# A change to a kernel

A Trainium2 kernel in Tile. Each change is traced through the code before it is run; then its result is given, and at the end why.

## The inputs

From the reference program:

~~~python
kernel_name = 'mk_macaron_d1_jaxref_r4_a65c74'
~~~

The reference program's inputs, by name, type and shape:

~~~text
L0_attn_x: float32 [8, 1024, 256]
L0_attn_gamma_h: float32 [256]
L0_attn_wq_h: float32 [256, 512]
L0_attn_wkv_h: float32 [256, 1024]
L0_attn_wo_h: float32 [512, 256]
L0_attn_ln_g: float32 [256]
L0_attn_ln_b: float32 [256]
L0_attn_wqkv_l: float32 [256, 1536]
L0_attn_wo_l: float32 [512, 256]
L0_attn_rt_q: float32 [256]
L0_attn_rt_kv: float32 [256]
L0_ffn_router_w: float32 [256, 8]
L0_ffn_router_b: float32 [8]
L0_ffn_W1: float32 [8, 256, 128]
L0_ffn_b1: float32 [8, 128]
L0_ffn_W2: float32 [8, 128, 256]
L0_ffn_b2: float32 [8, 256]
~~~

## The kernel

This version passes the check below. Parts that the changes do not touch are left out, as marked.

~~~python
from contextlib import ExitStack
import concourse.bass as bass
import concourse.tile as tile
from concourse import mybir
from concourse.bass import ts
from concourse.masks import make_identity
from concourse._compat import with_exitstack
F32 = mybir.dt.float32
F32R = mybir.dt.float32r
BF16 = mybir.dt.bfloat16
I32 = mybir.dt.int32
AF = mybir.ActivationFunctionType
ALU = mybir.AluOpType
AX = mybir.AxisListType
PSUM = bass.MemoryType.PSUM
DRAM = bass.MemoryType.DRAM
SP = mybir.EngineType.SP
SYNC = mybir.DependencyInfo(mybir.DependencyClass.Sync, mybir.DependencyReason.DATA)
P = 128
B, N, D = 8, 1024, 256
NT = N // P
KD = D // P
E, FE = 8, 128
H, DH, W = 8, 64, 64
INNER = H * DH
NP_ = H // 2
NSEL = 256
HALF = 512
NB = 2 * NT + E - 1
EPS = 1e-5
NEG = -3.0e38
@with_exitstack
def macaron(
    ctx: ExitStack,
    tc: tile.TileContext,
# ... lines 36 to 51 left out
):
    nc = tc.nc
    ve, ac, po, pe = nc.vector, nc.scalar, nc.gpsimd, nc.tensor
    cons = ctx.enter_context(tc.tile_pool(name="cons", bufs=1))
    dram = ctx.enter_context(tc.tile_pool(name="dram", bufs=1, space=DRAM))
    def const(shape, name, dt=F32):
        return cons.tile(shape, dt, tag=name, name=name)
    def load(pool, src, name):
        t = pool.tile(list(src.shape), F32, tag=name, name=name)
        nc.scalar.dma_start(out=t, in_=src)
        return t
# ... lines 63 to 65 left out
    ident = const([P, P], "ident")
# ... lines 67 to 69 left out
    before = const([P, P], "before", BF16)
# ... lines 71 to 75 left out
    after = const([P, P], "after", BF16)
# ... lines 77 to 88 left out
    )
    def iota(shape, name, pattern, base, chan, dt=F32):
        t = const(shape, name, dt)
        po.iota(
            t, pattern=pattern, base=base, channel_multiplier=chan,
            allow_small_or_imprecise_dtypes=True,
        )
        return t
# ... lines 97 to 105 left out
    x1d = [dram.tile([N, D + 1], F32, tag=f"x1d{b}", name=f"x1d{b}") for b in range(B)]
    hrd = [dram.tile([N, D], F32, tag=f"hrd{b}", name=f"hrd{b}") for b in range(B)]
    xg = [dram.tile([NB * P, D], F32, tag=f"xg{i}", name=f"xg{i}") for i in range(2)]
    yg = [dram.tile([NB * P, D], F32, tag=f"yg{i}", name=f"yg{i}") for i in range(2)]
    b2hl = const([2 * E, D], "b2hl", F32R)
    mv2 = const([P, B, NT, 2], "mv2")
    rs2 = const([P, B, NT], "rs2")
    def split(dst_hi, dst_lo, src):
        ve.tensor_copy(dst_hi, src)
        ve.tensor_tensor(dst_lo, src, dst_hi, op=ALU.subtract)
    with tc.tile_pool(name="init", bufs=1) as ip:
        zero = ip.tile([P, 4, D], F32, tag="zero", name="zero")
        po.memset(zero, 0.0)
        for g in xg:
            for b in range(0, NB, 4):
                n = min(4, NB - b)
                nc.sync.dma_start(
                    out=g[b * P : (b + n) * P, :].rearrange("(t p) d -> p t d", p=P),
                    in_=zero[:, :n, :],
                )
        b2_sb = ip.tile([2 * E, D], F32, tag="b2_sb", name="b2_sb")
        for i in range(2):
            nc.scalar.dma_start(out=b2_sb[i * E : (i + 1) * E, :], in_=b2)
        b2h = ip.tile([2 * E, D], F32R, tag="b2h", name="b2h")
        b2l = ip.tile([2 * E, D], F32R, tag="b2l", name="b2l")
        split(b2h, b2l, b2_sb)
        nc.sync.dma_start(out=b2hl.bitcast(F32)[:E, :], in_=b2h.bitcast(F32)[:E, :])
        nc.sync.dma_start(out=b2hl.bitcast(F32)[E:, :], in_=b2l.bitcast(F32)[E:, :])
    def stats(pool, src, mv, rstd, n):
        st = pool.tile([P, NT, 6], F32, tag="st", name=f"st_{n}", bufs=2)
        vs = pool.tile([P, NT], F32, tag="vs", name=f"vs_{n}", bufs=2)
        for t in range(NT):
            ve.bn_stats(st[:, t, :], src[:, t, :])
            ve.bn_aggr(mv[:, t, :], st[:, t, :])
        ve.tensor_scalar_add(vs, mv[:, :, 1], EPS)
        po.tensor_tensor(rstd, vs, mhalf, op=ALU.pow)
    def normalise(dst, src, mv, rstd, t):
        ve.tensor_scalar(
            dst, src, mv[:, t, 0:1], rstd[:, t : t + 1], op0=ALU.subtract, op1=ALU.mult
        )
    def small(pool, shape, name, n, dt=F32, bufs=1):
        return pool.tile(shape, dt, tag=name, name=f"{name}_{n}", bufs=bufs)
    def ffn(sp, pp, h, par, n):
        def bank(name):
            return pp.tile([P, HALF], F32, tag="f", name=f"{name}_{n}")
        mv = small(sp, [P, NT, 2], "mv", n, bufs=2)
        rstd = small(sp, [P, NT], "rstd", n, bufs=2)
        stats(sp, h, mv, rstd, n)
        y = small(sp, [P, NT, D], "y", n)
        for t in range(NT):
            normalise(y[:, t, :], h[:, t, :], mv, rstd, t)
        lg = small(sp, [P, NT, E], "lg", n)
        for hf in range(2):
            yT = small(sp, [P, KD, HALF], "yT", f"{n}_{hf}")
            for k in range(KD):
                pt = bank(f"pt{hf}{k}")
                for i in range(4):
                    pe.transpose(pt[:, ts(i, P)], y[:, 4 * hf + i, ts(k, P)], ident)
                ac.copy(yT[:, k, :], pt)
            pl = bank(f"pl{hf}")
            for i in range(4):
                for k in range(KD):
# ... lines 168 to 176 left out
            )
        def over_e(a):
            return a.unsqueeze(2).to_broadcast([P, NT, E])
        oh = small(sp, [P, 2, NT, E], "oh", n)
# ... lines 181 to 190 left out
            ve.tensor_tensor(key, cur, over_e(top[:, k, :]), op=ALU.is_equal)
            ve.tensor_tensor(
                key, key, first.unsqueeze(1).to_broadcast([P, NT, E]), op=ALU.mult
            )
            ve.tensor_reduce(kmx, key, axis=AX.X, op=ALU.max)
            ve.tensor_tensor(oh[:, k], key, over_e(kmx), op=ALU.is_equal)
        gt = small(sp, [P, 2, NT], "gt", n)
        rr = small(sp, [P, NT], "rr", n)
        ve.tensor_tensor(rr, top[:, 1, :], top[:, 0, :], op=ALU.subtract)
        ac.activation(rr, rr, AF.Exp)
        den = small(sp, [P, NT], "den", n)
        ve.tensor_scalar(den, rr, 1.0, 2.0, op0=ALU.add, op1=ALU.mult)
        ve.reciprocal(gt[:, 0, :], den)
        ve.tensor_tensor(gt[:, 1, :], gt[:, 0, :], rr, op=ALU.mult)
        mask = small(sp, [P, NT, E], "mask", n, BF16)
        ve.tensor_tensor(mask, oh[:, 0], oh[:, 1], op=ALU.add)
        pc = bank("pc")[:, : (NT + 1) * E].rearrange("p (t e) -> p t e", e=E)
        pe.matmul(pc[:, :NT, :], before, mask, start=True, stop=False, skip_group_check=True)
        for t in range(NT):
            pe.matmul(
                pc[:, t + 1 :, :], ones,
                mask[:, t : t + 1, :].to_broadcast([P, NT - t, E]),
# ... lines 213 to 229 left out
            op0=ALU.mult, op1=ALU.add,
        )
        for k in range(2):
            ve.tensor_tensor(oh[:, k], oh[:, k], pos, op=ALU.mult)
        sl = small(sp, [P, 2, NT], "sl", n)
        ve.tensor_reduce(sl, oh, axis=AX.X, op=ALU.add)
        slot = small(sp, [P, 2, NT], "slot", n, I32, bufs=2)
        ve.tensor_copy(slot, sl)
        ve.tensor_tensor(nb, nb, off, op=ALU.add)
        ebc = small(sp, [1, NB, E], "ebc", n)
        ve.tensor_tensor(
            ebc, blk[0:1].unsqueeze(2).to_broadcast([1, NB, E]),
            nb[0:1].unsqueeze(1).to_broadcast([1, NB, E]), op=ALU.is_ge,
        )
        ebf = small(sp, [1, NB], "ebf", n)
        ve.tensor_reduce(ebf, ebc, axis=AX.X, op=ALU.add)
        eb = small(sp, [1, NB], "eb", n, I32, bufs=2)
        ve.tensor_scalar_min(eb, ebf, float(E - 1))
        ends = small(sp, [P, 2, 2, E], "ends", n)
        for i in range(2):
# ... lines 250 to 260 left out
        hotb = small(sp, [2 * E, NB], "hotb", n, F32R, bufs=2)
        ve.scalar_tensor_tensor(
            hotb, blk[: 2 * E], col[:, 0:1], hotf, op0=ALU.is_ge, op1=ALU.mult
        )
        scat = []
        for t in range(NT):
            for k in range(2):
                i = po.indirect_dma_start(
                    out=xg[par][:, :],
                    out_offset=bass.IndirectOffsetOnAxis(ap=slot[:, k, t : t + 1], axis=0),
                    in_=y[:, t, :],
                    in_offset=None,
                ).ins
                if scat:
                    tc.declare_no_dep(i, group=f"scat_{n}", reason="slots are distinct")
                tc.add_to_no_dep_group(f"scat_{n}", i)
                scat.append(i)
        def weights(src, q0, nq, width):
            t = small(sp, [P, 4, KD * FE + 1], "rec", f"{n}_{q0}_{width}", bufs=3)
            for i in range(nq):
                e = nc.values_load(
                    eb[0:1, q0 + i : q0 + i + 1], engines=(SP,), min_val=0, max_val=E - 1,
                    skip_runtime_bounds_check_because="at most E - 1",
                )
                nc.sync.dma_start(
                    out=t[:, i, :width],
                    in_=src[bass.ds(e, 1)].rearrange("a p c -> p (a c)"),
                )
            return t
        def slots(d, q0, nq):
            return d[q0 * P : (q0 + nq) * P, :].rearrange("(t p) d -> p t d", p=P)
        act = small(sp, [P, NB, P], "act", n)
        for q0 in range(0, NB, 4):
            nq = min(4, NB - q0)
            xr = small(sp, [P, 4, D], "xr", f"{n}_{q0}", bufs=2)
            ld = nc.sync.dma_start(out=xr[:, :nq, :], in_=slots(xg[par], q0, nq)).ins
            for i in scat:
                tc.add_manual_dep(ld, i.name, SYNC, reason="rows in their slots")
            r1 = weights(wrec1, q0, nq, KD * FE + 1)
            ph = bank(f"ph{q0}").rearrange("p (i f) -> p i f", i=4)
            for i0 in range(0, nq, 2):
                ni = min(2, nq - i0)
                pt = bank(f"px{q0}{i0}").rearrange("p (i k s) -> p i k s", i=2, k=KD)
                xT = small(sp, [P, 2, KD, P], "xT", f"{n}_{q0}_{i0}", bufs=2)
                for i in range(ni):
                    for k in range(KD):
                        pe.transpose(pt[:, i, k, :], xr[:, i0 + i, ts(k, P)], ident)
                ac.copy(xT[:, :ni], pt[:, :ni])
                for i in range(ni):
                    for k in range(KD):
                        pe.matmul(
                            ph[:, i0 + i, :], r1[:, i0 + i, ts(k, FE)], xT[:, i, k, :],
                            start=(k == 0), stop=(k == KD - 1),
                        )
# ... lines 315 to 319 left out
        for q0 in range(0, NB, 4):
            nq = min(4, NB - q0)
            r2 = weights(wrec2, q0, nq, D)
            for i0 in range(0, nq, 2):
                ni = min(2, nq - i0)
                py = bank(f"py{q0}{i0}").rearrange("p (i d) -> p i d", i=2)
                for i in range(ni):
                    b = q0 + i0 + i
                    pe.matmul(
                        py[:, i, :], act[:, b, :], r2[:, i0 + i, :D], start=True, stop=False
                    )
                    pe.matmul(
                        py[:, i, :], hotb[:, b : b + 1].to_broadcast([2 * E, P]), b2hl,
                        start=False, stop=True,
                    )
                yr = small(sp, [P, 2, D], "yr", f"{n}_{q0}_{i0}", bufs=2)
                ac.copy(yr[:, :ni, :], py[:, :ni, :])
                nc.sync.dma_start(out=slots(yg[par], q0 + i0, ni), in_=yr[:, :ni, :])
        for t in range(NT):
            for k in range(2):
                r = small(sp, [P, D], "row", f"{n}_{t}_{k}", bufs=4)
                po.indirect_dma_start(
                    out=r,
                    out_offset=None,
                    in_=yg[par][:, :],
                    in_offset=bass.IndirectOffsetOnAxis(ap=slot[:, k, t : t + 1], axis=0),
                )
                ve.scalar_tensor_tensor(
                    h[:, t, :], r, gt[:, k, t : t + 1], h[:, t, :],
                    op0=ALU.mult, op1=ALU.add,
                )
    def softmax(sp, sim, width, a, n):
        m = sim.shape[1]
        nmax = small(sp, [P, 2], "nmax", n, bufs=3)[:, :m]
        ve.tensor_reduce(nmax, sim, axis=AX.X, op=ALU.max, negate=True)
        asum = small(sp, [P, 2], "asum", n, bufs=3)[:, :m]
        for i in range(m):
            ac.activation(
                a[:, i, :width], sim[:, i, :], AF.Exp, bias=nmax[:, i : i + 1],
                accum_out=asum[:, i : i + 1],
            )
        ve.reciprocal(asum, asum)
        po.tensor_tensor(
            a[:, :, :width], a[:, :, :width],
            asum.unsqueeze(2).to_broadcast([P, m, width]), op=ALU.mult,
        )
    def halves(dst_hi, dst_lo, src):
        ac.copy(dst_hi, src)
        ve.tensor_tensor(dst_lo, src, dst_hi, op=ALU.subtract)
    def fold(sp, dst, pav, width, n):
        tmp = small(sp, [DH, HALF], "tmp", n, bufs=2)
        ac.copy(tmp[:, :width], pav[DH:P, :width])
        ve.tensor_tensor(dst, pav[0:DH, :width], tmp[:, :width], op=ALU.add)
    def heavy(sp, pp, wts, sc, b):
        n = f"h{b}"
        wq_sb, wkv_sb, woh_sb, gam16 = wts
        def bank(name):
            return pp.tile([P, HALF], F32, tag="g", name=f"{name}_{n}")
        ps = bank("ps")
        pe.transpose(ps[: 2 * NT, :P], sc.rearrange("p r t -> p (r t)"), ident)
        scT = small(sp, [2 * NT, P], "scT", n)
        ac.copy(scT, ps[: 2 * NT, :P])
        sd = dram.tile([2 * NT, P], F32, tag="sd", name=f"sd_{n}", bufs=2)
        nc.sync.dma_start(out=sd, in_=scT)
        rows = small(sp, [P, 2, N], "rows", n)
        nc.sync.dma_start(
            out=rows.rearrange("p r i -> p (r i)"),
            in_=sd.rearrange("a b -> (a b)").partition_broadcast(P),
        )
        prk = bank("prk")[:, : 2 * NT].rearrange("p (r t) -> p r t", r=2)
        ve.memset(prk, 0.0)
        for r in range(2):
# ... lines 392 to 419 left out
        for r in range(2):
            for t in range(NT):
                hot = small(sp, [P, NSEL], "hot", f"{n}_{r}_{t}", BF16, bufs=3)
                ve.tensor_scalar(hot, iota_s, rank[:, r, t : t + 1], None, op0=ALU.is_equal)
                for jc in range(2):
                    pe.matmul(
                        pid[:, r, jc, :], hot[:, ts(jc, P)], tok[:, t, :],
                        start=False, stop=False, skip_group_check=True,
                    )
        idf = small(sp, [P, 2, 2], "idf", n)
        ve.tensor_reduce(idf, pid, axis=AX.X, op=ALU.add)
        idx = small(sp, [P, 2, 2], "idx", n, I32, bufs=2)
        ve.tensor_copy(idx, idf)
        zT = small(sp, [P, 2, KD, NSEL], "zT", n)
        for r in range(2):
            pz = bank(f"pz{r}").rearrange("p (k j) -> p k j", k=KD)
            for jc in range(2):
                xs = small(sp, [P, D + 1], "xs", f"{n}_{r}_{jc}", bufs=4)
                po.indirect_dma_start(
                    out=xs,
                    out_offset=None,
                    in_=x1d[b][:, :],
                    in_offset=bass.IndirectOffsetOnAxis(ap=idx[:, r, jc : jc + 1], axis=0),
                )
                xn = small(sp, [P, D], "xn", f"{n}_{r}_{jc}", bufs=2)
                ve.tensor_scalar_mul(xn, xs[:, :D], xs[:, D : D + 1])
                for k in range(KD):
                    pe.transpose(pz[:, k, ts(jc, P)], xn[:, ts(k, P)], ident)
            for k in range(KD):
                ve.tensor_scalar_mul(zT[:, r, k, :], pz[:, k, :], gam16[:, k : k + 1])
# ... lines 450 to 465 left out
        for jc in range(2):
            pv = bank(f"pv{jc}")
            for k in range(KD):
                pe.matmul(
                    pv, zT[:, 1, k, ts(jc, P)], wkv_sb[:, k, INNER:],
                    start=(k == 0), stop=(k == KD - 1),
                )
            halves(
                hv[:, jc, :, :DH], hv[:, jc, :, DH:], pv.rearrange("p (h d) -> p h d", h=H)
            )
        hoT = small(sp, [P, NP_, NSEL], "hoT", n)
        for p in range(NP_):
            for j in range(2):
                m = f"{n}_{p}_{j}"
                r = slice(j * DH, (j + 1) * DH)
                sim = pp.tile([P, 2, NSEL], F32, tag="sim", name=f"sim_{m}")
                for qt in range(2):
                    pe.matmul(
                        sim[:, qt, :], hq[r, p, ts(qt, P)], hk[r, p, :], start=True, stop=True
                    )
                a = small(sp, [P, 2, NSEL], "a", m, bufs=2)
                softmax(sp, sim, NSEL, a, m)
                pa = pp.tile([P, 2, NSEL], F32, tag="pa", name=f"pa_{m}")
                for kc in range(2):
                    for qt in range(2):
                        pe.transpose(pa[:, kc, ts(qt, P)], a[:, qt, ts(kc, P)], ident)
                ah = small(sp, [P, 2, NSEL], "ah", m, F32R, bufs=2)
                al = small(sp, [P, 2, NSEL], "al", m, F32R, bufs=2)
                halves(ah, al, pa)
                pav = bank(f"pav{p}{j}")[:, :NSEL]
                i = 0
                for kc in range(2):
                    for half in (ah, al):
                        pe.matmul(
                            pav, hv[:, kc, 2 * p + j, :], half[:, kc, :],
                            start=(i == 0), stop=(i == 3),
                        )
                        i += 1
                fold(sp, hoT[r, p, :], pav, NSEL, m)
        for qt in range(2):
            pho = bank(f"pho{qt}")
            for p in range(NP_):
                pe.matmul(
                    pho[:, :D], hoT[:, p, ts(qt, P)], woh_sb[:, p, :],
                    start=(p == 0), stop=(p == NP_ - 1),
                )
            ho = small(sp, [P, D], "ho", f"{n}_{qt}", bufs=2)
            ac.copy(ho, pho[:, :D])
            po.indirect_dma_start(
                out=hrd[b][:, :],
                out_offset=bass.IndirectOffsetOnAxis(ap=idx[:, 0, qt : qt + 1], axis=0),
                in_=ho,
                in_offset=None,
                compute_op=ALU.add,
            )
    def tiles(d):
        return d.rearrange("(t p) d -> p t d", p=P)
    def pass1(ctx):
        wp = ctx.enter_context(tc.tile_pool(name="w1", bufs=1))
        hp = ctx.enter_context(tc.tile_pool(name="h1", bufs=2))
        sp = ctx.enter_context(tc.tile_pool(name="s1", bufs=1))
        pf = ctx.enter_context(tc.tile_pool(name="pf1", bufs=2, space=PSUM))
        pp = ctx.enter_context(tc.tile_pool(name="pp1", bufs=2, space=PSUM))
        def load_h(b):
            h = hp.tile([P, NT, D], F32, tag="h", name=f"h{b}")
            nc.sync.dma_start(out=h, in_=tiles(x[b]))
            return h
        h_next = load_h(0)
        rt_sb = wp.tile([P, 2, D], F32, tag="rt_sb", name="rt_sb")
        nc.scalar.dma_start(out=rt_sb, in_=rt.partition_broadcast(P))
        gam16 = load(wp, gamma_h, "gam")
        ve.tensor_scalar_mul(gam16, gam16, D**0.5)
        wts = (load(wp, wq_h, "wq"), load(wp, wkv_h, "wkv"), load(wp, wo_h, "woh"), gam16)
        for b in range(B):
            h = h_next
            if b + 1 < B:
                h_next = load_h(b + 1)
            ffn(sp, pf, h, b % 2, f"f{b}")
            nc.sync.dma_start(out=tiles(hrd[b]), in_=h)
            mv = small(sp, [P, NT, 2], "mva", b, bufs=2)
            rstd = small(sp, [P, NT], "rsa", b, bufs=2)
            stats(sp, h, mv, rstd, f"a{b}")
            x1 = small(sp, [P, NT, D + 1], "x1", b)
            sc = small(sp, [P, 2, NT], "sc", b, bufs=2)
            for t in range(NT):
                normalise(x1[:, t, :D], h[:, t, :], mv, rstd, t)
                for r in range(2):
                    junk = small(sp, [P, D], "junk", f"{b}_{t}_{r}", bufs=2)
                    ve.scalar_tensor_tensor(
                        junk, x1[:, t, :D], 1.0, rt_sb[:, r, :],
                        op0=ALU.mult, op1=ALU.mult, accum_out=sc[:, r, t : t + 1],
                    )
            stats(sp, x1[:, :, :D], mv2[:, b], rs2[:, b], f"b{b}")
            n2 = small(sp, [P, NT], "n2", b)
            ve.tensor_tensor(n2, mv2[:, b, :, 0], mv2[:, b, :, 0], op=ALU.mult)
            ve.tensor_tensor(n2, n2, mv2[:, b, :, 1], op=ALU.add)
            ve.tensor_scalar(n2, n2, float(D), 1e-24, op0=ALU.mult, op1=ALU.max)
            po.tensor_tensor(x1[:, :, D], n2, mhalf, op=ALU.pow)
            nc.sync.dma_start(out=tiles(x1d[b]), in_=x1)
            heavy(sp, pp, wts, sc, b)
    def pass2(ctx):
        wp = ctx.enter_context(tc.tile_pool(name="w2", bufs=1))
        hp = ctx.enter_context(tc.tile_pool(name="h2", bufs=2))
        sp = ctx.enter_context(tc.tile_pool(name="s2", bufs=1))
        pf = ctx.enter_context(tc.tile_pool(name="pf2", bufs=2, space=PSUM))
        pp = ctx.enter_context(tc.tile_pool(name="pp2", bufs=2, space=PSUM))
        lng_sb = load(wp, ln_g, "lng_sb")
        lnb_sb = load(wp, ln_b, "lnb_sb")
        wol_sb = load(wp, wo_l, "wol_sb")
        wh = wp.tile([P, KD, 3 * INNER], F32R, tag="wh", name="wh")
        wl = wp.tile([P, KD, 3 * INNER], F32R, tag="wl", name="wl")
        for k in range(KD):
            for i in range(3):
                t = hp.tile([P, NT, D], F32, tag="h", name=f"wld{k}{i}")
                t = t.rearrange("p t d -> p (t d)")[:, :INNER]
                nc.scalar.dma_start(out=t, in_=wqkv_l[:, k, ts(i, INNER)])
                split(wh[:, k, ts(i, INNER)], wl[:, k, ts(i, INNER)], t)
        qd = wp.tile([P, 2 * NT, 2 * W], F32, tag="qd", name="qd")
        po.memset(qd, 0.0)
        NA = 4
        ab = [wp.tile([P, 512], F32, tag=f"ab{i}", name=f"ab{i}") for i in range(NA)]
        for a in ab:
            po.memset(a[:, 192:256], 0.0)
        NR = 4
        rh = wp.tile([P, NR, 4, 2 * W], F32R, tag="rh", name="rh")
        rl = wp.tile([P, NR, 4, 2 * W], F32R, tag="rl", name="rl")
        rhf = rh.rearrange("p c s q -> p (c s) q")
        rlf = rl.rearrange("p c s q -> p (c s) q")
        def bank(name):
            return pf.tile([P, HALF], F32, tag="f", name=name)
        for b in range(B):
            n = f"l{b}"
            xh = small(sp, [P, KD, N], "xh", n, F32R)
            xl = small(sp, [P, KD, N], "xl", n, F32R)
            for hf in range(2):
                pt = [bank(f"pt_{n}_{hf}_{k}") for k in range(KD)]
                for i in range(4):
                    t = 4 * hf + i
                    xt = small(sp, [P, D], "xt", f"{n}_{t}", bufs=3)
                    nc.sync.dma_start(out=xt, in_=x1d[b][ts(t, P), :D])
                    normalise(xt, xt, mv2[:, b], rs2[:, b], t)
                    for k in range(KD):
                        pe.transpose(pt[k][:, ts(i, P)], xt[:, ts(k, P)], ident)
                for k in range(KD):
                    xf = small(sp, [P, HALF], "xf", f"{n}_{hf}_{k}", bufs=2)
                    ac.activation(
                        xf, pt[k], AF.Identity, bias=lnb_sb[:, k : k + 1],
                        scale=lng_sb[:, k : k + 1],
                    )
                    split(xh[:, k, ts(hf, HALF)], xl[:, k, ts(hf, HALF)], xf)
            def project(pt, w0, wn, t0, tn, tokens_out):
                i = 0
                for k in range(KD):
                    for wx, xx in ((wh, xh), (wl, xh), (wh, xl)):
                        w_ = wx[:, k, w0 : w0 + wn]
                        x_ = xx[:, k, t0 : t0 + tn]
                        l, r = (x_, w_) if tokens_out else (w_, x_)
                        pe.matmul(pt, l, r, start=(i == 0), stop=(i == 3 * KD - 1))
                        i += 1
            loT = small(sp, [P, NP_, N], "loT", n)
            for p in range(NP_):
# ... lines 627 to 640 left out
                for hf in range(2):
# ... lines 642 to 646 left out
                    for j in range(2):
# ... lines 648 to 652 left out
                        )
                def scores(out, w, k0, kn):
                    pe.matmul(out, qd[:, w, :], kT[:, k0 : k0 + kn], start=True, stop=True)
                pav = {}
                def times_v(c):
                    for j in range(2):
                        for w0, wn in (
                            ((0, 3),) if c == 0 else
                            ((5, 3), (8, 1)) if c == 3 else
                            ((7, 1), (8, 3)) if c == 4 else
                            ((13, 3),) if c == 7 else ((2 * c - 1, 4),)
                        ):
                            hf = w0 // NT
                            opens = (c, w0) in ((0, 0), (3, 8))
                            closes = (c, w0) in ((4, 7), (7, 13))
                            if opens:
                                pav[j, hf] = pp.tile(
                                    [P, HALF], F32, tag="pav", name=f"pav_{n}_{p}_{j}_{hf}"
                                )
                            dst = pav[j, hf][:, (w0 - NT * hf) * W : (w0 - NT * hf + wn) * W]
                            s0 = w0 - (2 * c - 1)
                            for i, half in enumerate((rh, rl)):
                                pe.matmul(
                                    dst,
                                    v[:, c, 2 * (p % 2) + j, :],
                                    half[:, c % NR, s0 : s0 + wn, j * W : (j + 1) * W],
                                    start=(opens and i == 0),
                                    stop=(closes and i == 1),
                                    skip_group_check=True,
                                )
                            if closes:
                                fold(
                                    sp, loT[j * DH : (j + 1) * DH, p, ts(hf, HALF)],
                                    pav[j, hf], HALF, f"{n}_{p}_{j}_{hf}",
                                )
                def edge(w, c, slot):
                    m = f"{n}_{p}_e{w}"
                    sim = pp.tile([P, 1, P], F32, tag="sim", name=f"sim_{m}")
                    scores(sim[:, 0, :], w, c * P, P)
                    a = small(sp, [P, 1, P], "ae", m, bufs=2)
                    softmax(sp, sim, P, a, m)
                    pa = pp.tile([P, P], F32, tag="pa", name=f"pa_{m}")
                    pe.transpose(pa, a[:, 0, :], ident)
                    halves(rh[:, c % NR, slot, :], rl[:, c % NR, slot, :], pa)
                edge(0, 0, 1)
                for c in range(1, NT):
                    m = f"{n}_{p}_{c}"
                    sim = pp.tile([P, 2, 3 * W], F32, tag="sim", name=f"sim_{m}")
                    for i in range(2):
                        w = 2 * c - 1 + i
                        scores(sim[:, i, :], w, (w - 1) * W, 3 * W)
                    a = ab[(p * (NT - 1) + c - 1) % NA]
                    softmax(sp, sim, 3 * W, a.rearrange("p (i k) -> p i k", i=2), m)
                    pa = pp.tile([P, 4, P], F32, tag="pa", name=f"pa_{m}")
                    for i, k0 in enumerate((0, 3 * W, 2 * W, 5 * W)):
                        pe.transpose(pa[:, i, :], a[:, k0 : k0 + P], ident)
                    q = 4 * ((c - 1) % NR) + 2
                    if c % NR:
                        halves(rhf[:, q : q + 4, :], rlf[:, q : q + 4, :], pa)
                    else:
                        halves(rhf[:, q : q + 2, :], rlf[:, q : q + 2, :], pa[:, 0:2, :])
                        halves(rhf[:, 0:2, :], rlf[:, 0:2, :], pa[:, 2:4, :])
                    times_v(c - 1)
                edge(2 * NT - 1, NT - 1, 2)
                times_v(NT - 1)
            h = hp.tile([P, NT, D], F32, tag="h", name=f"g{b}")
            for t in range(NT):
                hr = small(sp, [P, D], "hr", f"{n}_{t}", bufs=3)
                nc.sync.dma_start(out=hr, in_=hrd[b][ts(t, P), :])
                pw = bank(f"pw_{n}_{t}")
                for p in range(NP_):
                    pe.matmul(
                        pw[:, :D], loT[:, p, ts(t, P)], wol_sb[:, p, :],
                        start=(p == 0), stop=(p == NP_ - 1),
                    )
                ve.tensor_tensor(h[:, t, :], pw[:, :D], hr, op=ALU.add)
            ffn(sp, pf, h, b % 2, f"g{b}")
            nc.sync.dma_start(out=tiles(out[b]), in_=h)
    for one_pass in (pass1, pass2):
        with ExitStack() as c:
            one_pass(c)
def kernel(**inputs):
    import numpy as np
    import concourse.bacc as bacc
    from concourse.bass_utils import run_bass_kernel_spmd
    def rows(a):
        a = np.asarray(a)
        return a.reshape(-1, P, a.shape[-1]).transpose(1, 0, 2)
    def column(a):
        return np.asarray(a).reshape(-1, P).T
    at = {k[len("L0_attn_") :]: v for k, v in inputs.items() if k.startswith("L0_attn_")}
    ff = {k[len("L0_ffn_") :]: v for k, v in inputs.items() if k.startswith("L0_ffn_")}
    w1 = np.asarray(ff["W1"]).reshape(E, KD, P, FE).transpose(0, 2, 1, 3)
# ... lines 746 to 766 left out
    for name, a in given.items():
        a = np.ascontiguousarray(a)
        arrays[f"in_{name}"] = a
        args.append(
            nc.dram_tensor(f"in_{name}", a.shape, mybir.dt.from_np(a.dtype), kind="ExternalInput").ap()
        )
    args.append(nc.dram_tensor("out_x", (B, N, D), F32, kind="ExternalOutput").ap())
    with tile.TileContext(nc) as tc:
        macaron(tc, *args)
    r = run_bass_kernel_spmd(nc, [arrays], core_ids=[0])
    return r.results[0]["out_x"]
~~~

## The check

Each version is built for the chip and then run in the instruction-level simulator with its race detector on. The run must end, and the outputs must be finite and agree with the reference within bounds. A version can fail by a data race, a semaphore race, a deadlock, NaN or inf, wrong values, a read of memory that it has not written, or a refusal by the build. The simulator fills memory that was never written with NaN and refuses most reads of bytes that still belong to an earlier tile. Tile gives a tile its slot at its first write; tiles of one tag take their slots in the order in which the code first writes them, while other ready work may be reordered; a deadlock over slots is found when the kernel is built.

## Change 1, to the kernel above

~~~diff
--- before.py
+++ after.py
@@ -131,9 +131,13 @@
         split(b2h, b2l, b2_sb)
         nc.sync.dma_start(out=b2hl.bitcast(F32)[:E, :], in_=b2h.bitcast(F32)[:E, :])
         nc.sync.dma_start(out=b2hl.bitcast(F32)[E:, :], in_=b2l.bitcast(F32)[E:, :])
-    def stats(pool, src, mv, rstd, n):
-        st = pool.tile([P, NT, 6], F32, tag="st", name=f"st_{n}", bufs=2)
-        vs = pool.tile([P, NT], F32, tag="vs", name=f"vs_{n}", bufs=2)
+    def small(pool, shape, name, n, dt=F32, bufs=1):
+        return pool.tile(shape, dt, tag=name, name=f"{name}_{n}", bufs=bufs)
+    def tiles(d):
+        return d.rearrange("(t p) d -> p t d", p=P)
+    def stats(pool, src, mv, rstd, kind, n):
+        st = small(pool, [P, NT, 6], f"st{kind}", n)
+        vs = small(pool, [P, NT], f"vs{kind}", n)
         for t in range(NT):
             ve.bn_stats(st[:, t, :], src[:, t, :])
             ve.bn_aggr(mv[:, t, :], st[:, t, :])
@@ -143,14 +147,12 @@
         ve.tensor_scalar(
             dst, src, mv[:, t, 0:1], rstd[:, t : t + 1], op0=ALU.subtract, op1=ALU.mult
         )
-    def small(pool, shape, name, n, dt=F32, bufs=1):
-        return pool.tile(shape, dt, tag=name, name=f"{name}_{n}", bufs=bufs)
-    def ffn(sp, pp, h, par, n):
+    def dispatch(sp, pp, h, par, n, tag="f"):
         def bank(name):
-            return pp.tile([P, HALF], F32, tag="f", name=f"{name}_{n}")
+            return pp.tile([P, HALF], F32, tag=tag, name=f"{name}_{n}")
         mv = small(sp, [P, NT, 2], "mv", n, bufs=2)
         rstd = small(sp, [P, NT], "rstd", n, bufs=2)
-        stats(sp, h, mv, rstd, n)
+        stats(sp, h, mv, rstd, "f", n)
         y = small(sp, [P, NT, D], "y", n)
         for t in range(NT):
             normalise(y[:, t, :], h[:, t, :], mv, rstd, t)
@@ -194,7 +196,7 @@
             )
             ve.tensor_reduce(kmx, key, axis=AX.X, op=ALU.max)
             ve.tensor_tensor(oh[:, k], key, over_e(kmx), op=ALU.is_equal)
-        gt = small(sp, [P, 2, NT], "gt", n)
+        gt = small(sp, [P, 2, NT], "gt", n, bufs=3)
         rr = small(sp, [P, NT], "rr", n)
         ve.tensor_tensor(rr, top[:, 1, :], top[:, 0, :], op=ALU.subtract)
         ac.activation(rr, rr, AF.Exp)
@@ -233,7 +235,7 @@
             ve.tensor_tensor(oh[:, k], oh[:, k], pos, op=ALU.mult)
         sl = small(sp, [P, 2, NT], "sl", n)
         ve.tensor_reduce(sl, oh, axis=AX.X, op=ALU.add)
-        slot = small(sp, [P, 2, NT], "slot", n, I32, bufs=2)
+        slot = small(sp, [P, 2, NT], "slot", n, I32, bufs=3)
         ve.tensor_copy(slot, sl)
         ve.tensor_tensor(nb, nb, off, op=ALU.add)
         ebc = small(sp, [1, NB, E], "ebc", n)
@@ -275,6 +277,11 @@
                     tc.declare_no_dep(i, group=f"scat_{n}", reason="slots are distinct")
                 tc.add_to_no_dep_group(f"scat_{n}", i)
                 scat.append(i)
+        return dict(h=h, par=par, n=n, scat=scat, eb=eb, hotb=hotb, slot=slot, gt=gt)
+    def experts(sp, pp, f):
+        par, n, scat, eb, hotb = (f[k] for k in ("par", "n", "scat", "eb", "hotb"))
+        def bank(name, tag="f"):
+            return pp.tile([P, HALF], F32, tag=tag, name=f"{name}_{n}")
         def weights(src, q0, nq, width):
             t = small(sp, [P, 4, KD * FE + 1], "rec", f"{n}_{q0}_{width}", bufs=3)
             for i in range(nq):
@@ -297,7 +304,7 @@
             for i in scat:
                 tc.add_manual_dep(ld, i.name, SYNC, reason="rows in their slots")
             r1 = weights(wrec1, q0, nq, KD * FE + 1)
-            ph = bank(f"ph{q0}").rearrange("p (i f) -> p i f", i=4)
+            ph = bank(f"ph{q0}", "ph").rearrange("p (i f) -> p i f", i=4)
             for i0 in range(0, nq, 2):
                 ni = min(2, nq - i0)
                 pt = bank(f"px{q0}{i0}").rearrange("p (i k s) -> p i k s", i=2, k=KD)
@@ -335,6 +342,8 @@
                 yr = small(sp, [P, 2, D], "yr", f"{n}_{q0}_{i0}", bufs=2)
                 ac.copy(yr[:, :ni, :], py[:, :ni, :])
                 nc.sync.dma_start(out=slots(yg[par], q0 + i0, ni), in_=yr[:, :ni, :])
+    def combine(sp, f):
+        h, par, n, slot, gt = (f[k] for k in ("h", "par", "n", "slot", "gt"))
         for t in range(NT):
             for k in range(2):
                 r = small(sp, [P, D], "row", f"{n}_{t}_{k}", bufs=4)
@@ -370,11 +379,10 @@
         tmp = small(sp, [DH, HALF], "tmp", n, bufs=2)
         ac.copy(tmp[:, :width], pav[DH:P, :width])
         ve.tensor_tensor(dst, pav[0:DH, :width], tmp[:, :width], op=ALU.add)
-    def heavy(sp, pp, wts, sc, b):
-        n = f"h{b}"
-        wq_sb, wkv_sb, woh_sb, gam16 = wts
+    def choose(sp, pp, sc, b):
+        n = f"c{b}"
         def bank(name):
-            return pp.tile([P, HALF], F32, tag="g", name=f"{name}_{n}")
+            return pp.tile([P, HALF], F32, tag="r", name=f"{name}_{n}")
         ps = bank("ps")
         pe.transpose(ps[: 2 * NT, :P], sc.rearrange("p r t -> p (r t)"), ident)
         scT = small(sp, [2 * NT, P], "scT", n)
@@ -430,6 +438,12 @@
         ve.tensor_reduce(idf, pid, axis=AX.X, op=ALU.add)
         idx = small(sp, [P, 2, 2], "idx", n, I32, bufs=2)
         ve.tensor_copy(idx, idf)
+        return idx
+    def heavy(sp, p1, p2, wts, idx, b):
+        n = f"h{b}"
+        wq_sb, wkv_sb, woh_sb, gam16 = wts
+        def bank(name):
+            return p2.tile([P, HALF], F32, tag="g", name=f"{name}_{n}")
         zT = small(sp, [P, 2, KD, NSEL], "zT", n)
         for r in range(2):
             pz = bank(f"pz{r}").rearrange("p (k j) -> p k j", k=KD)
@@ -478,14 +492,14 @@
             for j in range(2):
                 m = f"{n}_{p}_{j}"
                 r = slice(j * DH, (j + 1) * DH)
-                sim = pp.tile([P, 2, NSEL], F32, tag="sim", name=f"sim_{m}")
+                sim = p2.tile([P, 2, NSEL], F32, tag="sim", name=f"sim_{m}")
                 for qt in range(2):
                     pe.matmul(
                         sim[:, qt, :], hq[r, p, ts(qt, P)], hk[r, p, :], start=True, stop=True
                     )
                 a = small(sp, [P, 2, NSEL], "a", m, bufs=2)
                 softmax(sp, sim, NSEL, a, m)
-                pa = pp.tile([P, 2, NSEL], F32, tag="pa", name=f"pa_{m}")
+                pa = p1.tile([P, 2, NSEL], F32, tag="pa", name=f"pa_{m}")
                 for kc in range(2):
                     for qt in range(2):
                         pe.transpose(pa[:, kc, ts(qt, P)], a[:, qt, ts(kc, P)], ident)
@@ -518,33 +532,25 @@
                 in_offset=None,
                 compute_op=ALU.add,
             )
-    def tiles(d):
-        return d.rearrange("(t p) d -> p t d", p=P)
+    def pool(ctx, name, bufs=1, space=None):
+        kw = {} if space is None else {"space": space}
+        return ctx.enter_context(tc.tile_pool(name=name, bufs=bufs, **kw))
     def pass1(ctx):
-        wp = ctx.enter_context(tc.tile_pool(name="w1", bufs=1))
-        hp = ctx.enter_context(tc.tile_pool(name="h1", bufs=2))
-        sp = ctx.enter_context(tc.tile_pool(name="s1", bufs=1))
-        pf = ctx.enter_context(tc.tile_pool(name="pf1", bufs=2, space=PSUM))
-        pp = ctx.enter_context(tc.tile_pool(name="pp1", bufs=2, space=PSUM))
-        def load_h(b):
-            h = hp.tile([P, NT, D], F32, tag="h", name=f"h{b}")
-            nc.sync.dma_start(out=h, in_=tiles(x[b]))
-            return h
-        h_next = load_h(0)
+        wp = pool(ctx, "w1")
+        hp = pool(ctx, "h1", 4)
+        sp = pool(ctx, "s1")
+        p1 = pool(ctx, "pa1", 1, PSUM)
+        p2 = pool(ctx, "pb1", 2, PSUM)
         rt_sb = wp.tile([P, 2, D], F32, tag="rt_sb", name="rt_sb")
         nc.scalar.dma_start(out=rt_sb, in_=rt.partition_broadcast(P))
         gam16 = load(wp, gamma_h, "gam")
         ve.tensor_scalar_mul(gam16, gam16, D**0.5)
         wts = (load(wp, wq_h, "wq"), load(wp, wkv_h, "wkv"), load(wp, wo_h, "woh"), gam16)
-        for b in range(B):
-            h = h_next
-            if b + 1 < B:
-                h_next = load_h(b + 1)
-            ffn(sp, pf, h, b % 2, f"f{b}")
+        def norms(h, b):
             nc.sync.dma_start(out=tiles(hrd[b]), in_=h)
-            mv = small(sp, [P, NT, 2], "mva", b, bufs=2)
-            rstd = small(sp, [P, NT], "rsa", b, bufs=2)
-            stats(sp, h, mv, rstd, f"a{b}")
+            mv = small(sp, [P, NT, 2], "mva", b)
+            rstd = small(sp, [P, NT], "rsa", b)
+            stats(sp, h, mv, rstd, "a", b)
             x1 = small(sp, [P, NT, D + 1], "x1", b)
             sc = small(sp, [P, 2, NT], "sc", b, bufs=2)
             for t in range(NT):
@@ -555,20 +561,35 @@
                         junk, x1[:, t, :D], 1.0, rt_sb[:, r, :],
                         op0=ALU.mult, op1=ALU.mult, accum_out=sc[:, r, t : t + 1],
                     )
-            stats(sp, x1[:, :, :D], mv2[:, b], rs2[:, b], f"b{b}")
+            stats(sp, x1[:, :, :D], mv2[:, b], rs2[:, b], "b", b)
             n2 = small(sp, [P, NT], "n2", b)
             ve.tensor_tensor(n2, mv2[:, b, :, 0], mv2[:, b, :, 0], op=ALU.mult)
             ve.tensor_tensor(n2, n2, mv2[:, b, :, 1], op=ALU.add)
             ve.tensor_scalar(n2, n2, float(D), 1e-24, op0=ALU.mult, op1=ALU.max)
             po.tensor_tensor(x1[:, :, D], n2, mhalf, op=ALU.pow)
             nc.sync.dma_start(out=tiles(x1d[b]), in_=x1)
-            heavy(sp, pp, wts, sc, b)
+            return sc
+        f, sc, idx = {}, {}, {}
+        for i in range(B + 4):
+            if 0 <= i - 4 < B:
+                heavy(sp, p1, p2, wts, idx[i - 4], i - 4)
+            if 0 <= i - 3 < B:
+                idx[i - 3] = choose(sp, p1, sc[i - 3], i - 3)
+            if 0 <= i - 2 < B:
+                combine(sp, f[i - 2])
+                sc[i - 2] = norms(f[i - 2]["h"], i - 2)
+            if 0 <= i - 1 < B:
+                experts(sp, p1, f[i - 1])
+            if i < B:
+                h = hp.tile([P, NT, D], F32, tag="h", name=f"h{i}")
+                nc.sync.dma_start(out=h, in_=tiles(x[i]))
+                f[i] = dispatch(sp, p1, h, i % 2, f"f{i}", "r")
     def pass2(ctx):
-        wp = ctx.enter_context(tc.tile_pool(name="w2", bufs=1))
-        hp = ctx.enter_context(tc.tile_pool(name="h2", bufs=2))
-        sp = ctx.enter_context(tc.tile_pool(name="s2", bufs=1))
-        pf = ctx.enter_context(tc.tile_pool(name="pf2", bufs=2, space=PSUM))
-        pp = ctx.enter_context(tc.tile_pool(name="pp2", bufs=2, space=PSUM))
+        wp = pool(ctx, "w2")
+        hp = pool(ctx, "h2", 2)
+        sp = pool(ctx, "s2")
+        p1 = pool(ctx, "pa2", 1, PSUM)
+        p2 = pool(ctx, "pb2", 2, PSUM)
         lng_sb = load(wp, ln_g, "lng_sb")
         lnb_sb = load(wp, ln_b, "lnb_sb")
         wol_sb = load(wp, wo_l, "wol_sb")
@@ -592,24 +613,26 @@
         rhf = rh.rearrange("p c s q -> p (c s) q")
         rlf = rl.rearrange("p c s q -> p (c s) q")
         def bank(name):
-            return pf.tile([P, HALF], F32, tag="f", name=name)
-        for b in range(B):
+            return p1.tile([P, HALF], F32, tag="q", name=name)
+        def light(b):
             n = f"l{b}"
             xh = small(sp, [P, KD, N], "xh", n, F32R)
             xl = small(sp, [P, KD, N], "xl", n, F32R)
             for hf in range(2):
-                pt = [bank(f"pt_{n}_{hf}_{k}") for k in range(KD)]
+                xts = []
                 for i in range(4):
                     t = 4 * hf + i
-                    xt = small(sp, [P, D], "xt", f"{n}_{t}", bufs=3)
+                    xt = small(sp, [P, D], "xt", f"{n}_{t}", bufs=5)
                     nc.sync.dma_start(out=xt, in_=x1d[b][ts(t, P), :D])
                     normalise(xt, xt, mv2[:, b], rs2[:, b], t)
-                    for k in range(KD):
-                        pe.transpose(pt[k][:, ts(i, P)], xt[:, ts(k, P)], ident)
+                    xts.append(xt)
                 for k in range(KD):
-                    xf = small(sp, [P, HALF], "xf", f"{n}_{hf}_{k}", bufs=2)
+                    pt = bank(f"pt_{n}_{hf}_{k}")
+                    for i in range(4):
+                        pe.transpose(pt[:, ts(i, P)], xts[i][:, ts(k, P)], ident)
+                    xf = small(sp, [P, HALF], "xf", f"{n}_{hf}_{k}", bufs=1)
                     ac.activation(
-                        xf, pt[k], AF.Identity, bias=lnb_sb[:, k : k + 1],
+                        xf, pt, AF.Identity, bias=lnb_sb[:, k : k + 1],
                         scale=lng_sb[:, k : k + 1],
                     )
                     split(xh[:, k, ts(hf, HALF)], xl[:, k, ts(hf, HALF)], xf)
@@ -666,7 +689,7 @@
                             opens = (c, w0) in ((0, 0), (3, 8))
                             closes = (c, w0) in ((4, 7), (7, 13))
                             if opens:
-                                pav[j, hf] = pp.tile(
+                                pav[j, hf] = p2.tile(
                                     [P, HALF], F32, tag="pav", name=f"pav_{n}_{p}_{j}_{hf}"
                                 )
                             dst = pav[j, hf][:, (w0 - NT * hf) * W : (w0 - NT * hf + wn) * W]
@@ -687,23 +710,23 @@
                                 )
                 def edge(w, c, slot):
                     m = f"{n}_{p}_e{w}"
-                    sim = pp.tile([P, 1, P], F32, tag="sim", name=f"sim_{m}")
+                    sim = p2.tile([P, 1, P], F32, tag="sim", name=f"sim_{m}")
                     scores(sim[:, 0, :], w, c * P, P)
                     a = small(sp, [P, 1, P], "ae", m, bufs=2)
                     softmax(sp, sim, P, a, m)
-                    pa = pp.tile([P, P], F32, tag="pa", name=f"pa_{m}")
+                    pa = p1.tile([P, P], F32, tag="pa", name=f"pa_{m}")
                     pe.transpose(pa, a[:, 0, :], ident)
                     halves(rh[:, c % NR, slot, :], rl[:, c % NR, slot, :], pa)
                 edge(0, 0, 1)
                 for c in range(1, NT):
                     m = f"{n}_{p}_{c}"
-                    sim = pp.tile([P, 2, 3 * W], F32, tag="sim", name=f"sim_{m}")
+                    sim = p2.tile([P, 2, 3 * W], F32, tag="sim", name=f"sim_{m}")
                     for i in range(2):
                         w = 2 * c - 1 + i
                         scores(sim[:, i, :], w, (w - 1) * W, 3 * W)
                     a = ab[(p * (NT - 1) + c - 1) % NA]
                     softmax(sp, sim, 3 * W, a.rearrange("p (i k) -> p i k", i=2), m)
-                    pa = pp.tile([P, 4, P], F32, tag="pa", name=f"pa_{m}")
+                    pa = p1.tile([P, 4, P], F32, tag="pa", name=f"pa_{m}")
                     for i, k0 in enumerate((0, 3 * W, 2 * W, 5 * W)):
                         pe.transpose(pa[:, i, :], a[:, k0 : k0 + P], ident)
                     q = 4 * ((c - 1) % NR) + 2
@@ -726,8 +749,16 @@
                         start=(p == 0), stop=(p == NP_ - 1),
                     )
                 ve.tensor_tensor(h[:, t, :], pw[:, :D], hr, op=ALU.add)
-            ffn(sp, pf, h, b % 2, f"g{b}")
-            nc.sync.dma_start(out=tiles(out[b]), in_=h)
+            return h
+        f = {}
+        for i in range(B + 1):
+            if i:
+                experts(sp, p1, f[i - 1])
+                combine(sp, f[i - 1])
+                nc.sync.dma_start(out=tiles(out[i - 1]), in_=f[i - 1]["h"])
+            if i < B:
+                h = light(i)
+                f[i] = dispatch(sp, p1, h, i % 2, f"g{i}")
     for one_pass in (pass1, pass2):
         with ExitStack() as c:
             one_pass(c)
@@ -771,7 +802,7 @@
             nc.dram_tensor(f"in_{name}", a.shape, mybir.dt.from_np(a.dtype), kind="ExternalInput").ap()
         )
     args.append(nc.dram_tensor("out_x", (B, N, D), F32, kind="ExternalOutput").ap())
-    with tile.TileContext(nc) as tc:
+    with tile.TileContext(nc, schedule_with_timeline_sim=True) as tc:
         macaron(tc, *args)
     r = run_bass_kernel_spmd(nc, [arrays], core_ids=[0])
     return r.results[0]["out_x"]
~~~

### Trace

1. The hunks in order.
 - `small` and `tiles` move up. `stats` takes a `kind` and uses tags `st{kind}` and `vs{kind}`, one buffer each.
 - `ffn` splits into `dispatch` (PSUM tag by argument), `experts` (tags "f" and "ph") and `combine`. `gt` and `slot` go to 3 buffers.
 - `heavy` splits into `choose` (tag "r") and `heavy` (p2 "g" and "sim", p1 "pa").
 - `pool` helper added. pass1 has `h` with 4 buffers, PSUM pools p1×1 and p2×2, `mva`/`rsa` with 1, a `norms` function and a five-stage loop to B+4.
 - pass2 has p1/p2, bank tag "q", `xt` with 5, `xf` with 1, `pt` allocated per k, `light`, and a loop to B+1.
 - `TileContext` gains `schedule_with_timeline_sim=True`.

2. Names. `stats` calls `small(pool, [P, NT, 6], f"st{kind}", n)`. `small` is now defined above it, and the calls pass "f", "a" or "b". The tile names are stf_f0, sta_0 and stb_0, all distinct. The new function `pool` is shadowed by the parameter `pool` in `load`, `small` and `stats`, so each still gets its tile pool. `experts` unpacks par, n, scat, eb and hotb. Its visible body also uses r1, act, b2hl and xg, all local or outer. `combine` unpacks h, par, n, slot and gt, which covers its body. In `heavy`, the visible `pp.tile` calls became `p2.tile` and `p1.tile`, and `idx` is a parameter.

3. PSUM in pass1. p1 has tags r, f, ph and pa at one bank each, 4 banks. p2 has g and sim at two each, 4 banks. The total is 8, which the Trainium skill's PSUM page gives as the banks per partition. In pass2, p1 has q, f, ph and pa (4), and p2 has sim and pav at two each (4). That is 8 again. `dispatch` in pass2 defaults to "f" and opens no fifth tag.

4. Pipeline indices in pass1. At i=0 only dispatch(0) runs. At i=1: experts(0), dispatch(1). At i=2: combine(0), norms(0), experts(1), dispatch(2). At i=3: choose(0), combine(1), norms(1), experts(2), dispatch(3). At i=4: heavy(0), choose(1), combine(2), norms(2), experts(3), dispatch(4). The last trip is i=11, with heavy(7) alone. Every dictionary key is filled one trip earlier.

5. Must a slot recycle while a later stage still needs it, which could close a cycle?
 - `h`: dispatch(4) loads h4 after norms(2) in code. h3 is live and h4 is new, so four buffers suffice.
 - `slot`/`gt`: slot 4 is written after combine(2). Live are 3 and 4, with 3 buffers.
 - `eb`/`hotb`: written by dispatch(i) after experts(i-1), two buffers, no reader of an older one remaining.
 - `sc`: choose(i-3) precedes norms(i-2). `idx`: heavy(i-4) precedes choose(i-3). Two buffers each.
 - `y`, `x1`, `act`, `mva`: one buffer, and every reader lies inside the same stage call.
 Each recycled tile's last reader precedes the new writer in code, so none of these closes a cycle.

6. DRAM by parity. scatter(i) writes xg[i%2] in trip i, and experts(i) reads it in trip i+1. scatter(i+2) comes in trip i+2. yg[i%2] is written by experts(i) in trip i+1, read by combine(i) in trip i+2 before experts(i+1) writes the other parity, and rewritten in trip i+3. The sequence on each buffer is still write, read, write. Scatters of one batch are exempt only among `scat_{n}`. The loads keep `for i in scat: tc.add_manual_dep(ld, ...)`, with `scat` carried in the dict. The DMA page warns that two DMAs are ordered only by the completion semaphore. These Sync edges supply that for the load.

7. x1d and hrd. `norms` writes hrd[b] from h after `combine`. heavy(b), two trips later, gathers x1d[b] and adds into hrd[b] with `compute_op=ALU.add`. Nothing else touches the batch between, and the tile dependencies on one DRAM tile order both. pass2 reads afterwards.

8. One-buffer bank tags. Is a second bank of one tag needed before the first is read out?
 - dispatch: `pt` is copied to `yT` before the next `pt`, and `pl` follows the copies. The readout of `pl` is in left-out lines inside the hf loop. `pc`'s readers and any bank opened before they finish are partly left out.
 - experts: `ph{q0}` has its own tag now. Otherwise, with one bank, `ph` and `px` would clash: `ph` stays open across two `px` banks. px0 is released by `ac.copy(xT...)` before px2 is written, and `ph` is read by left-out lines. `py` is released by `ac.copy(yr...)`.
 - choose: `ps` is copied to scT before `prk`. Whether `prk` is drained before `pid` is first written lies in left-out lines. The visible use of `rank` as the scalar for `hot` is compatible with a drained copy.
 - heavy: `g` and `sim` keep two buffers. `pa` is read out by `halves` before the next `pa`.

9. light's transposes. Earlier both `pt[k]` were open at once, which one "q" bank could not hold. Now `pt` is per k: four transposes, an activation into xf, then `split`. `xts` holds 4 live tiles of `xt` with 5 buffers. The fifth tile waits only for the first one's k=1 transpose, which does not depend on it. `xf` with one buffer waits for `split`. No cycle. `pw` uses "q" and is drained each t.

10. `pav` with two slots. The opens are (0,0) for j=0,1, then (3,8). The close of hf 0 is (4,7). The third tile's first write is coded before pav[0,0]'s last matmul. Is that a deadlock? The (4,7) matmul touches a different tile and reads rh chunk 0, so it does not depend on the (3,8) matmul and can go ahead. The pending (3,8) reads chunk 3. Does the new single `pa` bank block chunk 0? The c=4 and c=5 `halves` write chunk 3 slots 2,3, then chunk 0 and chunk 1 slots 0,1. Their older readers, times_v(0) and times_v(1) and those of the previous `p`, are done. `pa` is therefore released, (4,7) runs, `fold` frees a slot and (3,8) proceeds. The same holds for j=1. Both `pav` buffers are as before.

11. Accumulation bits. `prk` and `pid` move to tag "r", whose banks carry other bits. `prk` shows `ve.memset(prk, 0.0)`. The PSUM page says accumulating onto zero and overwriting agree, so stale bits in a memset region do no harm. The `pid` zeroing is in left-out lines the diff does not alter.

12. Space. pass1 grows mainly by two `h` tiles of 8 KiB. The visible tags sum to roughly 165 KiB with constants, against about 208 usable, though hidden tags prevent a total. In pass2, `xt` adds 2×1024 and `xf` gives back 2048. `st` drops from 384 to 192 bytes and `vs` from 64 to 32, while `gt` adds 2×64 and `slot` 64. The net is -32 bytes before padding, so pass2 stays about where it fitted.

13. Engines. No new instruction form appears. `ac.activation` reads PSUM and writes SBUF, GpSimd still touches only SBUF, and `combine` keeps its operands. The scheduler flag alters the order of ready work. Synchronisation still comes from tracked dependencies.

14. Weighing. Nothing visible fails. The riskiest new access is the single-bank reuse, above all the pt/ph overlap, closed by `bank(f"ph{q0}", "ph")` and the per-k `pt = bank(...)` in `light`. The remaining risk is a hidden second live "r" or "q" bank, which would deadlock at build, or the pass1 space. The forecast is a pass.

Verdict before the run: it passes the check (chance of passing: 77 in 100).

### Result

The version passed the check.

## Why change 1 passed

A near version deadlocked:

~~~text
DeadlockException: Deadlock detected!
Tile xt_l0_3_11788 (needed by I-11789, InstDMACopy from kernel.py::626) is waiting for a slot of tag 'xt' of pool 's2' (bufs=3); all of that tag's slots are held by xt_l0_0_11773, xt_l0_1_11778, xt_l0_2_11783.
Tile pt_l0_0_1_11772 (needed by I-11777, InstMatmult from kernel.py::629) is waiting for a slot of tag 'q' of pool 'pa2' (bufs=1); all of that tag's slots are held by pt_l0_0_0_11771.
Tile hr_l0_3_12931 (needed by I-12932, InstDMACopy from kernel.py::742) is waiting for a slot of tag 'hr' of pool 's2' (bufs=3); all of that tag's slots are held by hr_l0_0_12907, hr_l0_1_12915, hr_l0_2_12923.
[cut]
~~~

From that version to this one (the hunks that bear on the fault; 4 others are left out):

~~~diff
--- before.py
+++ after.py
@@ -620,16 +620,18 @@
             xl = small(sp, [P, KD, N], "xl", n, F32R)
             for hf in range(2):
-                pt = [bank(f"pt_{n}_{hf}_{k}") for k in range(KD)]
+                xts = []
                 for i in range(4):
                     t = 4 * hf + i
-                    xt = small(sp, [P, D], "xt", f"{n}_{t}", bufs=3)
+                    xt = small(sp, [P, D], "xt", f"{n}_{t}", bufs=5)
                     nc.sync.dma_start(out=xt, in_=x1d[b][ts(t, P), :D])
                     normalise(xt, xt, mv2[:, b], rs2[:, b], t)
-                    for k in range(KD):
-                        pe.transpose(pt[k][:, ts(i, P)], xt[:, ts(k, P)], ident)
+                    xts.append(xt)
                 for k in range(KD):
-                    xf = small(sp, [P, HALF], "xf", f"{n}_{hf}_{k}", bufs=2)
+                    pt = bank(f"pt_{n}_{hf}_{k}")
+                    for i in range(4):
+                        pe.transpose(pt[:, ts(i, P)], xts[i][:, ts(k, P)], ident)
+                    xf = small(sp, [P, HALF], "xf", f"{n}_{hf}_{k}", bufs=1)
                     ac.activation(
-                        xf, pt[k], AF.Identity, bias=lnb_sb[:, k : k + 1],
+                        xf, pt, AF.Identity, bias=lnb_sb[:, k : k + 1],
                         scale=lng_sb[:, k : k + 1],
                     )
~~~

The place most easily broken was the start of `light`, where two transposed banks meet a tag cut to one buffer. `bank` in pass2 now draws tag "q" from `p1`, `bufs=1`.

In the near version `pt = [bank(f"pt_{n}_{hf}_{k}") for k in range(KD)]` kept two "q" tiles open, and the i loop wrote both. The k=0 bank is freed only after its `ac.activation`, which needs the transposes of all four `xt`. The k=1 transpose of the first `xt` needs the second bank. The message shows this: `pt_l0_0_1` waits while `pt_l0_0_0` holds the only slot. `xt_l0_3` waits because `xt_l0_0` to `xt_l0_2` each still owe a k=1 transpose, and `bufs=3` has no fourth slot. So k=0 can never finish.

The passing version opens `pt = bank(f"pt_{n}_{hf}_{k}")` inside the k loop, after `xts` has collected four tiles under `bufs=5`. Bank k=0 gets its four transposes, is read by the activation and freed before k=1 writes. The rule, that a slot is reusable only when its holder's accesses are done, comes from the message and Tile's slot allocation. The old kernel was protected by `pf` with `bufs=2`.

The `hr_l0_3` line is likely a consequence: `pw` needs the same "q" bank.

On a chip. No chip run of this version is shown, and a pass in the simulator leaves that open.

The trace in hindsight. Step 9 decided it, naming both the two open banks and the per-k cure. 

Step 9 is false where it says that the fifth tile waits for the first one's k=1 transpose: with `bufs=5` the fifth `xt` takes the free fifth slot, and the sixth is the one that waits for the first. Its conclusion stands.

Step 4 is false where it says that every dictionary key is filled one trip earlier: `combine` and `norms` read `f[i - 2]`, which `dispatch` filled two trips earlier. The order still holds.

Step 8 rested on left-out lines for `pl`, `pc`, `ph` and `prk`; step 11 for `pid`. Step 12's pass1 figure was a guess, and hidden tags stayed out of it. The pass settles, for the checker, the slot, fit and hidden-bank doubts.

To carry over. When a change cuts a PSUM tag to one buffer, check each place that keeps two tiles of that tag open in one loop, and count how many input tiles must stay live until the first bank can be read out.
